# A change to a kernel

A Trainium2 kernel in raw Bass. Each change is traced through the code before it is run; then its result is given, and at the end why.

## The inputs

From the reference program:

~~~python
kernel_name = 'mk_cond_seq_d1_seqx_r2_45b632'
~~~

The reference program's inputs, by name, type and shape:

~~~text
x: float32 [2, 2048, 512]
cond_1024: float32 [2, 512]
L0_cond_Wqkv: float32 [512, 1536]
L0_cond_Wproj: float32 [512, 512]
L0_cond_bproj: float32 [512]
L0_cond_W1: float32 [512, 2048]
L0_cond_b1: float32 [2048]
L0_cond_W2: float32 [2048, 512]
L0_cond_b2: float32 [512]
L0_cond_g1: float32 [512]
L0_cond_be1: float32 [512]
L0_cond_g2: float32 [512]
L0_cond_be2: float32 [512]
L0_cond_Wada: float32 [512, 3072]
L0_cond_bada: float32 [3072]
~~~

## The kernel

This version passes the check below. Parts that the changes do not touch are left out, as marked.

~~~python
from collections import namedtuple
from contextlib import ExitStack
import concourse.bass as bass
from concourse import mybir
F32 = mybir.dt.float32
F32R = mybir.dt.float32r
BF16 = mybir.dt.bfloat16
ACT = mybir.ActivationFunctionType
ALU = mybir.AluOpType
AX = mybir.AxisListType
P = 128
BATCH, SEQ, D = 2, 2048, 512
HEADS, HD = 16, 32
HID = 4 * D
TOK = BATCH * SEQ
KT = D // P
HT = HID // P
CH = 512
NCH = TOK // CH
TT = CH // P
GH = P // HD
NG = BATCH * HEADS // GH
KEYT = SEQ // P
QC = SEQ // CH
# ... lines 25 to 39 left out
class Common:
    def __init__(self, nc, ctx):
        self.sems = ctx
        def sb(name, shape, dt=F32):
            return ctx.enter_context(nc.sbuf_tensor(name, shape, dt))
        def dram(name, shape):
            return nc.dram_tensor(name, shape, F32, kind="Internal").ap()
# ... lines 47 to 54 left out
        self.qk = dram("qk_scratch", (2, 2, D, TOK))
        self.v = dram("v_scratch", (TOK, D))
        self.m = dram("m_scratch", (QC, 2, GH * CH))
        self.o = dram("o_scratch", (NG, P, SEQ))
        self.x2 = dram("x2_scratch", (TOK, D))
        self.xm2 = dram("xm2_scratch", (D, TOK))
        self.gates = dram("gate_scratch", (2 * BATCH * KT, P))
        self.o_stored = [ctx.enter_context(nc.semaphore(f"b_o_stored{u}")) for u in range(2)]
        self.x0_loaded = ctx.enter_context(nc.semaphore("b_x0_loaded"))
        self.x1_loaded = ctx.enter_context(nc.semaphore("b_x1_loaded"))
        self.o_loaded = [ctx.enter_context(nc.semaphore(f"b_o_loaded{n}")) for n in range(3)]
        self.o_hi_ready = ctx.enter_context(nc.semaphore("b_o_hi_ready"))
        self.o_lo_ready = ctx.enter_context(nc.semaphore("b_o_lo_ready"))
        self.xb_ready = ctx.enter_context(nc.semaphore("b_x_with_bias_ready"))
        self.x2_ready = ctx.enter_context(nc.semaphore("b_x2_ready"))
        with ExitStack() as staged:
            self.xn = staged.enter_context(nc.sbuf_tensor("xn", [P, TT, D], F32))
            self.y32 = staged.enter_context(nc.sbuf_tensor("y32", [P, 2, CH], F32))
        self.gate = sb("gate", [P, 2, BATCH, D])
        self.gbias = sb("gbias", [P, BATCH, D])
class Early:
    MROW = GH * TT
    def __init__(self, nc, ctx):
        def sb(name, shape, dt=F32):
            return ctx.enter_context(nc.sbuf_tensor(name, shape, dt))
# ... lines 80 to 105 stand in the diff
        self.plan, self.pooled = plan, pooled
        self.adds, self.released, done = [], [], 0
        for s, (pos, kt) in enumerate(plan.steps):
            chosen = pooled[plan.order[pos]]
            if kt not in chosen:
                self.released.append(done)
            elif kt == chosen[0]:
                self.released.append(done + 1)
            else:
                done += 1
                self.adds.append(s)
                self.released.append(done)
# ... lines 118 to 121 left out
    def first_direct(self, s):
        pos, _ = self.plan.steps[s]
# ... lines 124 to 129 left out
class Plan:
    POOLED = {3: (0, 1, 2, 3, 4, 5, 6, 8, 9, 10, 12, 13), 2: (0, 1, 2, 3, 4, 5, 6, 8, 9), 1: (0, 1, 2, 4, 5), 0: ()}
    POOLED_LAST = {3: (0, 1, 2, 4, 5, 6, 8, 9, 10, 12), 2: (0, 1, 4, 7), 1: (), 0: ()}
    def __init__(self):
        self.order = list(range(QC))[::-1]
        self.steps = [(pos, kt) for pos, c in enumerate(self.order) for kt in range((c + 1) * TT)]
        self.NS = len(self.steps)
        self.NB = self.NS // 2
# ... lines 138 to 140 left out
        self.batch = [[(pos, h, t, kc, min(CH, (c * TT + t + 1) * P - kc * CH))
                       for h in range(GH) for t in range(TT) for kc in range(c + 1)[::-1]]
# ... lines 143 to 155 left out
        self.selects = [s for s in range(self.NS) if self.diagonal(s)]
# ... lines 157 to 160 left out
        span, total, spent, at, passed = sum(weight.values()), sum(price), 0, 0, 0
        self.items, self.items_at = [], {b: [] for b in weight}
        for t in range(FROM, FROM + self.NB):
            b = t if t >= 1 else t + self.NB
            passed += weight[b]
            while at < len(work) and ((spent + price[at] / 2) * span <= passed * total or t == FROM + self.NB - 1):
                self.items_at[b].append((t < 1, len(self.items)))
                self.items.append(work[at])
                spent += price[at]
                at += 1
            if self.normed(b) is not None:
                self.items_at[b].append((t < 1, len(self.items)))
                self.items.append(("norm", self.normed(b)))
# ... lines 174 to 179 left out
        first = [i for d, i in self.items_at[1] if not d]
        self.tail, self.tail_at = self.items[:self.early + len(first)], {b: [] for b in range(1, self.NB + 2)}
        self.tail_at[1] = [(False, i) for i in first]
        rest = [it for it in self.items[len(self.tail):self.items.index(QC - 1)]
                if not self.norm(it) and (isinstance(it, int) or it[0])]
        at = 0
        for b in range(2, self.NB + 2):
            until = len(rest) * min(b - 1, LAST - 1) // (LAST - 1)
            found = rest[at:until]
            at = until
# ... lines 190 to 197 left out
            for it in found:
                self.tail_at[b].append((False, len(self.tail)))
                self.tail.append(it)
        self.readied, self.NR = {True: self.count(self.items), False: self.count(self.tail)}, self.count(self.items)[-1]
    def count(self, items):
        ready = [0]
        for it in items:
            ready.append(ready[-1] + (not self.norm(it)))
# ... lines 206 to 235 left out
    def through(self, pos, more=True):
# ... lines 237 to 246 left out
def phase_qkv(nc, K, E, L, x, cond, wada, bada, vecs, wqkv):
    with ExitStack() as ctx:
        def sb(name, shape, dt=F32):
            return ctx.enter_context(nc.sbuf_tensor(name, shape, dt))
        def pb(name, shape):
            return ctx.enter_context(nc.psum_tensor(name, shape, F32))
        def sem(name):
            return K.sems.enter_context(nc.semaphore(name))
        NT = 3 * D // P
        w_raw, ada, xs, xn, y32, st_v = E.w_raw, E.ada, E.xs, K.xn, K.y32, E.st_v
# ... lines 257 to 307 left out
        E.qk_stored = qk_stored
# ... lines 309 to 322 left out
        E.v_ready, E.last_v = v_ready, xs[:, 1, :, :]
        E.c_ready, E.acc_ready, E.acc_free, E.mx_ready, E.mx_free = c_ready, acc_ready, acc_free, mx_ready, mx_free
        held = sem("a_wait_carrier")
        held_dve = sem("a_dve_wait_carrier")
        def part(w):
# ... lines 328 to 353 left out
        def sync(sp):
# ... lines 355 to 357 left out
            def load_w(w):
                sp.dma_start(w_raw[:, :, part(w)], wqkv[:, part(w)].rearrange("(t p) n -> p t n", p=P)).then_inc(w_loaded[w], 16)
            def load_x(n, u):
                sp.dma_start(xs[:, u, :, :], x[n * CH:(n + 1) * CH, :].rearrange("(t p) d -> p t d", p=P)).then_inc(x_loaded[u], 16)
# ... lines 362 to 365 left out
            for at, v in vecs:
                n = v.shape[0] // P
                sp.dma_start(vrow[at:at + n, :], v.rearrange("(t p) -> t p", p=P)).then_inc(v_loaded, 16)
# ... lines 369 to 409 left out
            sp.dma_start(E.v_sb[:, :, :], K.v[0:SEQ, 0:P].rearrange("(t p) d -> p t d", p=P)).then_inc(v_loaded0, 16)
# ... lines 411 to 414 left out
            sp.dma_start(raw(E.q_st[3 * HD:3 * HD + 2, 0, :, :]),
                         K.m[0, :, :].rearrange("a (h n) -> a h n", h=GH)).then_inc(q_loaded, 16)
            sp.wait_ge(q_loaded, 64)
            sp.wait_ge(v_loaded0, 16)
        def gpsimd(pool):
# ... lines 420 to 429 left out
            for w in (1, 2):
                for t in range(KT):
                    nc.gpsimd.tensor_tensor(w_lo[:, t, part(w)], w_raw[:, t, part(w)], raw(w_hi[:, t, part(w)]), ALU.subtract).then_inc(w_split[w], 1)
            pool.wait_ge(small_pe, 4)
            nc.gpsimd.memset(raw(E.k_st[3 * HD:3 * HD + 2, :, :]), 1.0).then_inc(c_ready, 1)
        def scalar(act):
            def w_high(w):
                act.wait_ge(w_loaded[w], 16)
                nc.scalar.activation(w_hi[:, :, part(w)], w_raw[:, :, part(w)], ACT.Copy).then_inc(w_hi_ready, 1)
# ... lines 439 to 479 left out
        def vector(dve):
# ... lines 481 to 498 left out
            def statistics(n, u):
# ... lines 500 to 506 left out
                nc.vector.tensor_scalar(ve[:, :], mv[:, :, 1], EPS, None, ALU.add).then_inc(var_ready, 1)
            def norm(n, u):
                at = [2]
# ... lines 510 to 520 left out
            def modulate(n, u, t):
                b = n // (NCH // BATCH)
                dve.wait_ge(tp_ready, n * KT + t + 1 + 1)
                nc.vector.tensor_scalar(y32[:, t % 2, :], tp[t % 2][:, :], aff(b, 0, t), aff(b, 1, t),
                                        ALU.mult, ALU.add).then_inc(tp_free, 1)
# ... lines 526 to 544 left out
            def modulation_sum(i):
# ... lines 546 to 551 left out
                else:
                    dve.wait_ge(mod_summed, i - BATCH + 1)
                    nc.vector.scalar_tensor_tensor(out=acc_of, in0=w, scalar=c, in1=acc_of, op0=ALU.mult, op1=ALU.add).then_inc(mod_summed, 1)
# ... lines 555 to 588 left out
            def item(i):
# ... lines 590 to 594 left out
                if kc == L.order[pos]:
                    await_count(dve, held_dve, mx_ready, i + 1)
                    nc.vector.tensor_tensor_reduce(unused[:, bank(i), 0:w], src[:, 0:w], K.mask_row[:, CH - w:], 1.0, LOWEST,
                                                   ALU.add, ALU.max, most).then_inc(mx_free, 1)
# ... lines 599 to 601 left out
                if i == len(L.batch[0]) - 1:
                    dve.wait_ge(mx_free, i + 1)
                    nc.vector.tensor_reduce(E.mcol[:, 0, :], E.part[:, 0, :, :], AX.X, ALU.max).then_inc(mcol_ready, 1)
            def turned(i, m):
                dve.wait_ge(mx_ready, i + 1)
                nc.vector.tensor_scalar(E.m_hi[:, 0, :], m, -1.0, None, ALU.mult).then_inc(m_ready, 1)
# ... lines 608 to 612 left out
            def w_low(w):
                dve.wait_ge(w_hi_ready, w + 1)
                nc.vector.tensor_tensor(w_lo[:, :, part(w)], w_raw[:, :, part(w)], raw(w_hi[:, :, part(w)]), ALU.subtract).then_inc(w_split[w], 1)
# ... lines 616 to 622 left out
            def first_y(t):
                dve.wait_ge(tp_ready, t + 1 + 1)
                nc.vector.tensor_scalar(y32[:, t % 2, :], tp[t % 2][:, :], aff(0, 0, t), aff(0, 1, t),
                                        ALU.mult, ALU.add).then_inc(tp_free, 1)
# ... lines 627 to 644 left out
        def tensor(pe):
# ... lines 646 to 662 left out
            def turn(n, t):
# ... lines 664 to 666 left out
                for s in range(TT):
                    ins = nc.tensor.transpose(tp[t % 2][:, s * P:(s + 1) * P], xn[:, s, t * P:(t + 1) * P], K.ident[:, :])
                ins.then_inc(tp_ready, 1)
            def first_tiles():
                pe.wait_ge(acc_free, KT)
                pe.wait_ge(w_split[0], 1)
                for t in range(KT):
                    pe.wait_ge(xm_ready, 2 * (t + 1))
                    for j in range(KT):
                        cols = slice(j * P, (j + 1) * P)
# ... lines 677 to 682 left out
            def body(n, u, more):
# ... lines 684 to 686 left out
                for j in range(0 if n else KT, NT):
# ... lines 688 to 692 left out
                    for t in range(KT):
                        if j < 2 * KT:
                            cols = slice(j * P, (j + 1) * P)
                            ops = terms(w_hi[:, t, cols], w_lo[:, t, cols], xm_hi[:, u, t, :], xm_lo[:, u, t, :])
                        else:
                            cols = slice((j - 2 * KT) * P, (j - 2 * KT + 1) * P)
                            ops = terms(xm_hi[:, u, t, cols], xm_lo[:, u, t, cols], w_hi[:, t, 2 * D:], w_lo[:, t, 2 * D:])
# ... lines 700 to 706 left out
                        for at in modulated(n, j)[t:t + 1]:
                            modulation(*at)
# ... lines 709 to 712 left out
            def modulation(m, part_of, b):
                if m == part_of == b == 0:
                    pe.wait_ge(mod_summed, KT * KT * BATCH)
                at = 2 * ((m * KT + part_of) * BATCH + b)
                ins = nc.tensor.matmul(misc[:, at:at + 2], mod_acc[:, m, b, part_of * P:(part_of + 1) * P], K.ones[:, 0:2],
                                       start=True, stop=True)
                if at == 2 * ((M1 - M0) * BATCH - 1):
                    ins.then_inc(small_pe, 1)
            def item(i):
# ... lines 722 to 728 left out
                if isinstance(it, int):
                    pe.wait_ge(mcol_ready, 1)
                    nc.tensor.transpose(out[0:E.MROW, 0:P], E.mcol[:, 0, :], K.ident[:, :]).then_inc(mx_ready, 1)
# ... lines 732 to 745 left out
def phase_attention(nc, K, E, L, x, wproj, bproj):
    ROWS, MROWS = 3 * HD, 3 * HD + 2
    BUF = 5
    RING = 3
    SQ = 32
    PREPARE, FIRST_HIGH, FIRST_LOW = 13, 15, 30
    with ExitStack() as ctx:
        def sb(name, shape, dt=F32):
            return ctx.enter_context(nc.sbuf_tensor(name, shape, dt))
        def pb(name, shape):
# ... lines 756 to 762 stand in the diff
        psum_k = sb("psum_k", [P, 2, GH, CH])
        o_raw = sb("o_raw", [P, 2, CH])
        o_sb = sb("o_sb", [P, 2, CH])
        r_turn = sb("r_turn", [P, CH // SQ, SQ])
        r_inv = sb("r_inv", [P, CH // SQ, 1])
        unused = sb("unused", [P, 2 * RING, CH], BF16)
        part, mcol, m_hi, m_lo = E.part, E.mcol, E.m_hi, E.m_lo
# ... lines 770 to 801 left out
        gbias_ready = sem("b_gbias_ready")
        o_loaded, o_hi_ready, o_lo_ready = K.o_loaded, K.o_hi_ready, K.o_lo_ready
        E.item_taken, E.o_copied, E.r_taken = mx_free, o_copied, r_taken
# ... lines 805 to 807 left out
        def st_count(g, tiles):
            return GH * L.NS * g + tiles + 1
        def exp_count(g, tiles):
            return GH * L.NS * g + tiles + 1
        def pv_count(g, steps):
            return L.NS * g + steps + BUF
# ... lines 814 to 821 left out
        def ready_count(g, n, more=True):
# ... lines 823 to 828 left out
        def sync(sp):
            def place(g):
                return g // (HEADS // GH), g % (HEADS // GH)
            def load_k(g, u, kc):
                b, gg = place(g)
                cols = slice(kc * CH, (kc + 1) * CH)
                for row, hl in enumerate((0, 1, 0)):
                    sp.dma_start(raw(k_st[u][row * HD:(row + 1) * HD, :, cols]),
                                 K.qk[1, hl, bass.ds(gg * P, P), bass.ds(b * SEQ + kc * CH, CH)]
                                 .rearrange("(h r) n -> r h n", r=HD)).then_inc(k_loaded[u][kc], 16)
            def load_queries(g, pos, dst, loaded):
                b, gg = place(g)
                for row, hl in enumerate((0, 0, 1)):
                    sp.dma_start(raw(dst[row * HD:(row + 1) * HD, pos % 2, :, :]),
                                 K.qk[0, hl, bass.ds(gg * P, P), bass.ds(b * SEQ + L.order[pos] * CH, CH)]
# ... lines 844 to 846 left out
            def load_v(g, u):
                b, gg = place(g)
                sp.dma_start(v_sb[u][:, :, :],
                             K.v[bass.ds(b * SEQ, SEQ), bass.ds(gg * P, P)].rearrange("(t p) d -> p t d", p=P)).then_inc(v_loaded[u], 16)
            def load_m(pos):
                sp.dma_start(raw(q_st[ROWS:MROWS, pos % 2, :, :]),
                             K.m[pos, :, :].rearrange("a (h n) -> a h n", h=GH)).then_inc(q_loaded[pos % 2], 16)
            def store_m_load_q(g, pos):
                load_queries(g, pos, q_st, q_loaded)
                await_count(sp, held, m_ready, 2 * (QC * g + pos + 1))
                for hl, t in enumerate((m_hi, m_lo)):
# ... lines 858 to 862 left out
            def steps_done(g, pos):
                await_count(sp, held, st_ready, st_count(g, GH * (L.last[pos] + 1)))
# ... lines 865 to 885 left out
            def body(g, u, after, more):
# ... lines 887 to 903 left out
                else:
                    load_o(0)
                steps_done(g, 0)
                store_m_load_q(g, 2)
                jobs_done(g, 3, more)
                if more:
                    load_qx(g + 1, 1)
                else:
                    sp.wait_ge(p_ready, BATCH)
                    load_x(0, K.x0_loaded)
                store_o(g, 0)
# ... lines 915 to 920 stand in the diff
                    jobs_done(g, 0, more)
                    load_qx(g + 1, 2)
                    steps_done(g, 2)
                    store_m_load_q(g + 1, 0)
# ... lines 925 to 936 stand in the diff
            def load_x(n, loaded):
                sp.dma_start(E.xs_c[n][:, :, :], x[n * CH:(n + 1) * CH, :].rearrange("(t p) d -> p t d", p=P)).then_inc(loaded, 16)
            def load_projection():
                sp.dma_start(E.p_raw[:, :, :], wproj.rearrange("(t p) n -> p t n", p=P)).then_inc(p_loaded, 16)
                sp.dma_start(K.gate[:, :, :, :].rearrange("p w b d -> p (w b d)"),
                             K.gates.rearrange("(a r) n -> a (r n)", a=1).broadcast_to([P, 2 * BATCH * D])).then_inc(gates_loaded, 16)
                for b in range(BATCH):
                    sp.dma_start(K.gbias[:, b, :], bproj.rearrange("(a n) -> a n", a=1).broadcast_to([P, D])).then_inc(gates_loaded, 16)
# ... lines 945 to 948 left out
        def gpsimd(pool):
# ... lines 950 to 953 left out
            def select(g, s):
                n, m = L.selects.index(s), L.mid(s)
                await_count(pool, held_pool, exp_done, exp_count(g, GH * (s + 1)))
                tri = prob[:, s % BUF, :, m:m + P]
                nc.gpsimd.affine_select(out=tri, in_=tri, compare_op=ALU.is_ge, fill=0.0, base=0,
                                        pattern=[[0, GH], [1, P]], channel_multiplier=-1).then_inc(masked, 1)
            def add(g, s, more):
# ... lines 961 to 964 left out
                pool.wait_ge(exp_done, exp_count(g, GH * (s + 1)))
# ... lines 966 to 972 left out
                    src = dst
                nc.gpsimd.tensor_tensor(dst, src, prob[:, s % BUF, :, m:], ALU.add).then_inc(pool_added, 1)
            def body(g, u, after, more):
                for s in range(L.NS):
                    if s in L.selects:
                        select(g, s)
                    if s - 1 in L.sums[more].adds:
# ... lines 980 to 988 stand in the diff
            per_group(nc.gpsimd, body)
        def scalar(act):
            act.sem_inc(exp_done, 1)
            act.sem_inc(o_done, 2)
            act.sem_inc(o_copied, 1)
            def exps(g, s, more):
                m = L.mid(s)
# ... lines 996 to 998 left out
                for h in range(GH):
                    n = GH * s + h
                    act.wait_ge(st_ready, st_count(g, n + 1))
                    nc.scalar.activation(prob[:, s % BUF, h, m:], st[n % RING][:, m:], ACT.Exp, scale=SCALE).then_inc(exp_done, 1)
            def weights_high(b):
                act.wait_ge(p_ready, b + 1)
                for half in range(2):
                    tiles = slice(2 * half, 2 * half + 2)
                    nc.scalar.activation(E.p_hi[b][:, tiles, :], E.p_full[b][:, tiles, :], ACT.Copy).then_inc(p_hi_ready, 1)
            def o_high(n):
# ... lines 1009 to 1011 left out
                for t in range(KT):
                    nc.scalar.activation(E.o_hi[n][:, t, :], E.o_in[n][:, t, :], ACT.Copy).then_inc(o_hi_ready, 1)
# ... lines 1014 to 1017 left out
            def body(g, u, after, more):
                for b in range(1, L.NB + 1):
                    for s in (2 * b, 2 * b + 1):
                        if s < L.NS:
                            exps(g, s, more)
                        elif more:
                            exps(g + 1, s - L.NS, more)
# ... lines 1025 to 1033 left out
        def vector(dve):
# ... lines 1035 to 1038 left out
            def item(g, pre, ready, it, bank, spare):
# ... lines 1040 to 1044 left out
                most = part[:, pos % 2, h * TT + t, kc:kc + 1]
                if it is L.batch[pos][0] and QC * g + pos >= 2:
                    dve.wait_ge(mcol_ready, QC * g + pos - 1)
                if kc == L.order[pos]:
                    await_count(dve, held_dve, mx_ready, ready + 1)
                    nc.vector.tensor_tensor_reduce(spare[:, 0:w], bank[:, 0:w], K.mask_row[:, CH - w:], 1.0, LOWEST,
                                                   ALU.add, ALU.max, most).then_inc(mx_free, 1)
# ... lines 1052 to 1054 left out
                if it is L.batch[pos][-1]:
                    dve.wait_ge(mx_free, pre + 1 + 2)
                    nc.vector.tensor_reduce(mcol[:, pos % 2, :], part[:, pos % 2, :, 0:L.order[pos] + 1],
                                            AX.X, ALU.max).then_inc(mcol_ready, 1)
            def with_bias():
                dve.wait_ge(K.x0_loaded, 16)
                dve.wait_ge(gbias_ready, 1)
                for s in range(TT):
                    nc.vector.tensor_tensor(E.xs_c[0][:, s, :], K.gbias[:, 0, :], E.xs_c[0][:, s, :], ALU.add).then_inc(K.xb_ready, 1)
            def residual(ready, s, bank):
                dve.wait_ge(mx_ready, ready + 1)
                dve.wait_ge(K.xb_ready, s + 1)
                nc.vector.tensor_tensor(E.xs_c[0][:, s, :], bank[:, :], E.xs_c[0][:, s, :], ALU.add).then_inc(K.x2_ready, 1)
                dve.wait_ge(K.x2_ready, s + 1)
                dve.sem_inc(mx_free, 1)
            def turn(g, ready, pos, bank):
# ... lines 1071 to 1073 left out
                m = bank[0:E.MROW, 0:P]
                nc.vector.tensor_scalar(m_hi[:, pos % 2, :], m, -1.0, None, ALU.mult).then_inc(m_ready, 1)
                dve.wait_ge(m_ready, 2 * n + 1)
                nc.vector.scalar_tensor_tensor(out=m_lo[:, pos % 2, :], in0=m, scalar=-1.0, in1=raw(m_hi[:, pos % 2, :]),
# ... lines 1078 to 1103 left out
            def body(g, u, after, more):
                for b in range(1, L.NB + 1):
                    if not more and L.projected(b) and L.projected(b)[0] == 0:
                        with_bias()
# ... lines 1108 to 1120 left out
            def gate_weights(b):
                dve.wait_ge(gates_loaded, 16 * (1 + BATCH))
                dve.wait_ge(p_loaded, 16)
                for t in range(KT):
                    ins = nc.vector.tensor_tensor(E.p_full[b][:, t, :], E.p_raw[:, t, :], K.gate[:, 0, b, :], ALU.mult)
                ins.then_inc(p_ready, 1)
            def gate_bias():
                nc.vector.tensor_tensor(K.gbias[:, :, :], K.gbias[:, :, :], K.gate[:, 0, :, :], ALU.mult).then_inc(gbias_ready, 1)
            def weights_low(b):
                dve.wait_ge(p_hi_ready, 2 * b + 2)
                nc.vector.tensor_tensor(E.p_lo[b][:, :, :], E.p_full[b][:, :, :], raw(E.p_hi[b][:, :, :]), ALU.subtract).then_inc(p_split, 1)
# ... lines 1132 to 1135 left out
        def tensor(pe):
            pe.sem_inc(st_ready, 1)
            pe.sem_inc(pv_done, BUF)
            def item(g, u, it, out, free):
                pe.wait_ge(mx_free, free)
                if isinstance(it, int):
                    pe.wait_ge(mcol_ready, QC * g + it + 1)
                    nc.tensor.transpose(out[0:E.MROW, 0:P], mcol[:, it % 2, :], K.ident[:, :]).then_inc(mx_ready, 1)
# ... lines 1144 to 1151 left out
            def stream_items(g, u, b, more, at):
                found = L.stream(b, more)
                for rank, (d, i) in enumerate(found):
                    it = L.queue(more)[i]
                    if L.slot(rank, len(found)) in at and not L.norm(it) and not L.project(it):
                        turned = (d + L.group(0, it)) % 2
                        item(L.group(g + d, it), 1 - u if turned else u, it, mx[i % RING], item_count(g + d, i))
            def scores(g, u, s, between=lambda h: None):
# ... lines 1160 to 1163 left out
                for h in range(GH):
                    n = GH * s + h
# ... lines 1166 to 1169 left out
            def product(g, u, s, more):
# ... lines 1171 to 1177 left out
                pe.wait_ge(exp_done, exp_count(g, GH * (s + 1)))
                if L.diagonal(s):
                    pe.wait_ge(masked, mask_count(g, L.selects.index(s) + 1))
                for h in range(GH):
                    rows = slice(h * HD, (h + 1) * HD)
                    ins = nc.tensor.matmul(o_ps[rows, m:], v_sb[u][:, kt, rows], prob[:, s % BUF, h, m:],
                                           start=(kt == 0), stop=end)
                if L.sums[more].direct(s):
# ... lines 1186 to 1188 left out
                    for h in range(GH):
# ... lines 1190 to 1194 left out
            def total(g, s, pos, more):
# ... lines 1196 to 1200 left out
                pe.wait_ge(pool_added, add_count(g, n))
                for h in range(GH):
                    ins = nc.tensor.matmul(r_ps[h * HD:(h + 1) * HD, :], K.ones[:, 0:HD], psum_k[:, pos % 2, h, :],
                                           start=False, stop=True)
                ins.then_inc(r_ready, 1)
            def project(g, s, i, t):
                out, cols = mx[i % RING], slice(s * P, (s + 1) * P)
# ... lines 1208 to 1217 stand in the diff
                    ins.then_inc(mx_ready, 1)
            def body(g, u, after, more):
                for b in range(1, L.NB + 1):
                    share = None if more else L.projected(b)
                    if share and b == L.NB:
                        for t in range(KT):
                            project(g, *share, t)
                    for e in range(2):
                        s = 2 * b + e
                        def between(h):
                            stream_items(g, u, b, more, (GH * e + h,))
                            if share and h % 2 == 0:
                                project(g, *share, 2 * e + h // 2)
                        if s < L.NS:
                            scores(g, u, s, between)
                        elif more:
                            if not after:
                                pe.wait_ge(ones_ready, 1)
                            scores(g + 1, 1 - u, s - L.NS, between)
                    for s in (2 * b - 2, 2 * b - 1):
                        product(g, u, s, more)
            def first_items(s):
                def between(h):
                    if s == h == 0:
                        pe.wait_ge(E.acc_free, 3 * KT * NCH + 4)
                    for i in range(L.begun, L.early):
                        if L.slot(i - L.begun, L.early - L.begun) == GH * s + h and not L.norm(L.items[i]):
# ... lines 1245 to 1255 left out
def phase_project_mlp(nc, K, E, L, x, w1, w2, b2, out):
    with ExitStack() as ctx:
        def sb(name, shape, dt=F32):
            return ctx.enter_context(nc.sbuf_tensor(name, shape, dt))
        def over(*parts):
            with ExitStack() as staged:
                return [staged.enter_context(nc.sbuf_tensor(name, shape, dt)) for name, shape, dt in parts]
        def pb(name, shape):
            return ctx.enter_context(nc.psum_tensor(name, shape, F32))
        def sem(name):
            return K.sems.enter_context(nc.semaphore(name))
        OB = 3
        PIECE = CH
        NP = HID // PIECE
        LAG = 2
# ... lines 1271 to 1277 stand in the diff
            *((f"{n}2", TILE, F32R) for n in ("w1_lo", "w2_hi", "w2_lo")), ("w2_lo3", TILE, F32R))
        sb("shared", [P, 15, KT, CH])
        first = [sb(f"{n}0", TILE, F32R) for n in ("w1_hi", "w1_lo", "w2_hi", "w2_lo")]
        w1_hi, w1_lo = [first[0], at[1], w1_hi2, w1_hi3], [first[1], at[0], at[4], w1_lo3]
        w2_hi, w2_lo = [first[2], at[3], at[5], w2_hi3], [first[3], at[2], at[6], at[7]]
        gbias = sb("m_gbias", [P, BATCH, D])
        xm_hi = sb("m_xm_hi", TILE, F32R)
        xm_lo = sb("m_xm_lo", TILE, F32R)
        ms = sb("m_xs", [P, TT, D])
        g32 = sb("m_g32", [P, 2, CH])
        gated = sb("m_gated", [P, 2, D])
        bst = sb("p_bst", [P, TT, 6])
        mv = sb("p_mv", [P, TT, 2])
        ve = sb("p_ve", [P, TT])
        sd = sb("p_sd", [P, TT])
        rstd = sb("p_rstd", [P, TT])
        tmp = sb("p_tmp", [P, TT])
        tp = [pb(f"p_tp{i}", [P, CH]) for i in range(2)]
        acc = [pb(f"p_acc{i}", [P, D]) for i in range(TT)]
# ... lines 1297 to 1300 left out
        o_loaded, x_loaded = K.o_loaded, [K.x0_loaded, K.x1_loaded]
        hi_ready = sem("p_hi_ready")
        lo_ready = sem("p_lo_ready")
        xb_ready, x2_ready = K.xb_ready, K.x2_ready
# ... lines 1305 to 1314 left out
        w_hi_ready = sem("m_w_hi_ready")
# ... lines 1316 to 1334 left out
        def staged(i):
            return ms[:, i % 2 * 2:i % 2 * 2 + 2, :]
        def piece(i, w1_part, w2_part):
            half = slice(i % 2 * 2, i % 2 * 2 + 2)
            return (w1_part if i % 4 < 2 else w2_part)[i // 4][:, half, :]
        def sync(sp):
            def load_o(n):
                b = batch(n)
                if b:
                    for u in range(2):
                        sp.wait_ge(K.o_stored[u], 16 * 2 * NG)
                cols = slice((n % (NCH // BATCH)) * CH, (n % (NCH // BATCH) + 1) * CH)
                sp.dma_start(o_in[n % OB][:, :, :], K.o[b * KT:(b + 1) * KT, :, cols].rearrange("g p n -> p g n")).then_inc(o_loaded[n % OB], 16)
            def load_x(n):
                sp.dma_start(xs[n % 2][:, :, :], x[n * CH:(n + 1) * CH, :].rearrange("(t p) d -> p t d", p=P)).then_inc(x_loaded[n % 2], 16)
# ... lines 1350 to 1352 left out
            def load_piece(i):
# ... lines 1354 to 1358 left out
                sp.dma_start(staged(i), src.rearrange("(t p) n -> p t n", p=P)).then_inc(w_loaded[i % 2], 16)
            def load_xm(n):
                sp.dma_start(xr[:, :, :], K.xm2[:, n * CH:(n + 1) * CH].rearrange("(t p) n -> p t n", p=P)).then_inc(xm_loaded, 16)
            def load_x2(n):
                sp.dma_start(ms[:, :, :], K.x2[n * CH:(n + 1) * CH, :].rearrange("(t p) d -> p t d", p=P)).then_inc(m_loaded, 16)
            for b in range(BATCH):
                sp.dma_start(gbias[:, b, :], b2.rearrange("(a n) -> a n", a=1).broadcast_to([P, D])).then_inc(b_loaded, 16)
            sp.wait_ge(x2_ready, TT)
            load_o(OB)
            store_x2(0)
            for n in range(NCH):
                if n + 2 < NCH:
                    sp.wait_ge(xn_ready, TT * (n + 1))
                    sp.wait_ge(x2_stored[n % 2], 16 * (n // 2) + 16)
                    load_x(n + 2)
                if n < 6:
                    load_piece(n)
                if n + OB + 1 < NCH:
                    sp.wait_ge(acc_ready, TT * (n + 1))
                    load_o(n + OB + 1)
# ... lines 1379 to 1405 left out
        def gpsimd(pool):
            def low(n):
                if n >= OB:
                    pool.wait_ge(xn_ready, TT * (n - OB + 1))
                for t in range(KT):
                    pool.wait_ge(hi_ready, KT * (n - 2) + t + 1)
                    nc.gpsimd.tensor_tensor(o_lo[n % OB][:, t, :], o_in[n % OB][:, t, :], raw(o_hi[n % OB][:, t, :]),
                                            ALU.subtract).then_inc(lo_ready, 1)
            def with_bias(n):
# ... lines 1415 to 1422 stand in the diff
                    low(n + OB)
                with_bias(n + 2)
        def scalar(act):
            def high(n):
                act.wait_ge(o_loaded[n % OB], 16 * (n // OB + 1))
                for t in range(KT):
                    nc.scalar.activation(o_hi[n % OB][:, t, :], o_in[n % OB][:, t, :], ACT.Copy).then_inc(hi_ready, 1)
            def std(n):
# ... lines 1431 to 1440 left out
            def weight_high(i):
                act.wait_ge(w_loaded[i % 2], 16 * (i // 2 + 1))
                nc.scalar.activation(piece(i, w1_hi, w2_hi), staged(i), ACT.Copy).then_inc(w_hi_ready, 1)
            def tile(n, j):
# ... lines 1445 to 1447 left out
                                     bias=K.vcol[:, V_B1 + j:V_B1 + j + 1]).then_inc(hid_free, 1)
                act.wait_ge(hid_free, HT * n + j + 1 + HB)
                if j >= 4:
                    act.wait_ge(used, (HT - 1) * n + j - 3)
                elif n:
                    act.wait_ge(sum_ready, TT * n)
                nc.scalar.activation(g_hi[:, j % 4, :], g32[:, j % 2, :], ACT.Copy).then_inc(g_hi_ready, 1)
# ... lines 1455 to 1462 stand in the diff
                    modulate(n, t)
                if n == 0:
                    act.wait_ge(y_ready, KT + 2)
                    xm_high(0, y[:, 0, :, :])
                std(n + 1)
                if n + OB + 1 < NCH:
                    high(n + OB + 1)
# ... lines 1470 to 1486 left out
            xm_high(1, xr)
            for n in range(1, NCH):
                for j in range(HT):
                    tile(n, j)
                if n < NCH - 1:
                    act.wait_ge(xm_loaded, 16 * (n + 1))
                    xm_high(n + 1, xr)
        def vector(dve):
# ... lines 1495 to 1499 left out
            def residual(n):
                for t in range(TT):
                    dve.wait_ge(xb_ready, TT * n + t + 1)
                    dve.wait_ge(acc_ready, TT * (n - 1) + t + 1)
                    nc.vector.tensor_tensor(xs[n % 2][:, t, :], acc[t][:, :], xs[n % 2][:, t, :], ALU.add).then_inc(x2_ready, 1)
            def statistics(n):
# ... lines 1506 to 1512 left out
                nc.vector.tensor_scalar(ve[:, :], mv[:, :, 1], EPS, None, ALU.add).then_inc(var_ready, 1)
            def norm(n):
# ... lines 1515 to 1518 left out
                for t in range(TT):
                    nc.vector.tensor_scalar(xn[:, t, :], xs[n % 2][:, t, :], mv[:, t, 0:1], rstd[:, t:t + 1],
                                            ALU.subtract, ALU.mult).then_inc(xn_ready, 1)
            def weight_low(i):
                dve.wait_ge(w_hi_ready, i + 1)
                nc.vector.tensor_tensor(piece(i, w1_lo, w2_lo), staged(i), raw(piece(i, w1_hi, w2_hi)), ALU.subtract).then_inc(w_split, 1)
            def tile(n, j):
                dve.wait_ge(g_hi_ready, HT * n + j + 1)
                nc.vector.tensor_tensor(g_lo[:, j % 4, :], g32[:, j % 2, :], raw(g_hi[:, j % 4, :]),
# ... lines 1528 to 1532 left out
            def add_bias(n, s):
                dve.wait_ge(m_loaded, 16 * (n + 1))
                nc.vector.tensor_tensor(ms[:, s, :], gbias[:, batch(n), :], ms[:, s, :], ALU.add).then_inc(xb2_ready, 1)
            def finish(n):
                for s in range(TT):
# ... lines 1538 to 1541 left out
                    nc.vector.tensor_tensor(ms[:, s, :], gated[:, s % 2, :], ms[:, s, :], ALU.add).then_inc(out_ready, 1)
# ... lines 1543 to 1550 left out
            link(nc.vector.tensor_tensor(gbias[:, :, :], gbias[:, :, :], K.gate[:, 1, :, :], ALU.mult))
# ... lines 1552 to 1581 left out
        def tensor(pe):
            def project(n, s):
# ... lines 1584 to 1589 left out
                for t in range(KT):
                    if s == 0:
                        if n == 1:
                            pe.wait_ge(K.o_lo_ready, KT + t + 1)
# ... lines 1594 to 1669 left out
def build(nc, x, cond, wqkv, wproj, bproj, w1, b1, w2, b2, g1, be1, g2, be2, wada, bada, out):
# ... lines 1671 to 1673 left out
    with ExitStack() as ctx:
        K = Common(nc, ctx)
# ... lines 1676 to 1682 left out
        def _(sp):
# ... lines 1684 to 1687 left out
        def _(pool):
# ... lines 1689 to 1692 left out
        def _(act):
# ... lines 1694 to 1697 left out
        def _(dve):
# ... lines 1699 to 1702 left out
        def _(pe):
# ... lines 1704 to 1710 left out
def kernel(**inputs):
# ... lines 1712 to 1717 left out
    for name in _INS:
        a = _np.ascontiguousarray(inputs[name])
        arrays[f"in_{name}_dram"] = a
        args.append(nc.dram_tensor(f"in_{name}_dram", a.shape, _mybir.dt.from_np(a.dtype), kind="ExternalInput").ap())
    for i, (shape, dtype) in enumerate(_OUTS):
        dt = _mybir.dt.from_np(_np.dtype(dtype))
        args.append(nc.dram_tensor(f"out_{i}_dram", shape, dt, kind="ExternalOutput").ap())
# ... lines 1725 to 1727 left out
~~~

## The check

Each version is built for the chip and then run in the instruction-level simulator with its race detector on. The run must end, and the outputs must be finite and agree with the reference within bounds. A version can fail by a data race, a semaphore race, a deadlock, NaN or inf, wrong values, a read of memory that it has not written, or a refusal by the build. The simulator fills memory that was never written with NaN and refuses most reads of bytes that still belong to an earlier tile.

## Change 1, to the kernel above

~~~diff
--- before.py
+++ after.py
@@ -80,26 +80,27 @@
         def over(*parts):
             with ExitStack() as staged:
                 return [staged.enter_context(nc.sbuf_tensor(name, shape, dt)) for name, shape, dt in parts]
+        self.maxima_end = self.MROW * QC * 2 + self.MROW * 2 + 2 * P * 2
+        self.part = sb("part", [P, 2, self.MROW, QC])
+        self.mcol = sb("mcol", [P, 2, self.MROW])
+        self.m_hi = sb("m_hi", [self.MROW, 2, P], F32R)
+        self.m_lo = sb("m_lo", [self.MROW, 2, P], F32R)
         self.w_raw, self.ada, _, self.st_v, self.xs = over(
             ("w_raw", [P, KT, 3 * D], F32), ("ada", [P, KT, 2 * D], F32), ("rest_of_qx", [P, 4 * CH], F32),
             ("st_v", [P, TT, D], F32), ("xs", [P, 2, TT, D], F32))
         self.mod_raw, self.mod_acc = over(("mod_raw", [P, KT, KT, D], F32), ("mod_acc", [P, KT, BATCH, D], F32))
         at = over(*((f"{n}{b}", [P, KT, D], F32R) for b in range(BATCH) for n in ("p_hi", "p_lo")),
-                  *((n, [P, KT, CH], F32R) for n in ("o_lo0", "o_hi0", "under_x0", "o_lo1", "o_hi1", "o_lo2", "o_hi2")))
+                  *((n, [P, KT, CH], F32R) for n in ("o_lo0", "o_hi0", "under_x0", "o_lo1", "o_hi1")))
         self.p_hi, self.p_lo = at[0:4:2], at[1:4:2]
-        self.o_hi, self.o_lo = [at[5], at[8], at[10]], [at[4], at[7], at[9]]
+        self.o_hi, self.o_lo = [at[5], at[8]], [at[4], at[7]]
         at = over(*((n, [P, KT, D], F32) for n in ("under_p_hi0", "p_full0", "under_p_hi1", "p_full1", "o_in0", "under_o_hi0", "x0",
-                                                   "o_in1", "under_o_hi1", "o_in2", "under_o_hi2", "x1")))
-        self.p_full, self.o_in, self.xs_c = at[1:4:2], [at[4], at[7], at[9]], [at[6], at[11]]
+                                                   "o_in1")))
+        self.p_full, self.o_in, self.xs_c = at[1:4:2], [at[4], at[7]], [at[6]]
         _, self.p_raw = over(("under_p_raw", [P, 6, KT, D], F32), ("p_raw", [P, KT, D], F32))
         self.k_st = sb("k_st0", [P, GH, SEQ], F32R)
         self.qx_st = sb("qx_st", [P, 2, GH, CH], F32R)
         self.v_sb = sb("v_sb0", [P, KEYT, P])
         self.q_st = sb("q_st", [P, 2, GH, CH], F32R)
-        self.part = sb("part", [P, 2, self.MROW, QC])
-        self.mcol = sb("mcol", [P, 2, self.MROW])
-        self.m_hi = sb("m_hi", [self.MROW, 2, P], F32R)
-        self.m_lo = sb("m_lo", [self.MROW, 2, P], F32R)
         self.v_stored = ctx.enter_context(nc.semaphore("a_v_stored"))
 class Sums:
     def __init__(self, plan, pooled):
@@ -756,7 +757,17 @@
             return ctx.enter_context(nc.psum_tensor(name, shape, F32))
         def sem(name):
             return K.sems.enter_context(nc.semaphore(name))
+        with ExitStack() as staged:
+            split = staged.enter_context(nc.sbuf_tensor("k_split1", [P, GH, SEQ], F32R))
+        with ExitStack() as staged:
+            whole = staged.enter_context(nc.sbuf_tensor("k_whole1", [P, GH, SEQ], F32))
         k_st = [E.k_st, sb("k_st1", [P, GH, SEQ], F32R)]
+        quarter = [slice(c * CH, (c + 1) * CH) for c in range(QC)]
+        E.o_hi.append(split[:, :, quarter[0]])
+        E.o_lo.append(split[:, :, quarter[1]])
+        E.o_in.append(whole[:, :, quarter[1]])
+        E.xs_c.append(whole[:, :, quarter[2]])
+        E.xn_c = whole[:, :, quarter[3]]
         qx_st, q_st = E.qx_st, E.q_st
         v_sb = [E.v_sb, sb("v_sb1", [P, KEYT, P])]
         prob = sb("prob", [P, BUF, GH, CH])
@@ -915,6 +926,8 @@
                 stored_o(g, 0)
                 steps_done(g, 1)
                 store_m_load_q(g, 3)
+                if not more:
+                    load_x(1, K.x1_loaded)
                 store_o(g, 1)
                 stored_o(g, 1)
                 if more:
@@ -925,12 +938,10 @@
                 else:
                     steps_done(g, 2)
                     load_o(1)
+                    load_o(2)
                 store_o(g, 2)
                 stored_o(g, 2)
                 if not more:
-                    steps_done(g, QC - 1)
-                    load_o(2)
-                    load_x(1, K.x1_loaded)
                     store_o(g, QC - 1)
             def load_o(n):
                 sp.dma_start(E.o_in[n][:, :, :], K.o[0:KT, :, n * CH:(n + 1) * CH].rearrange("g p n -> p g n")).then_inc(o_loaded[n], 16)
@@ -980,9 +991,16 @@
                         add(g, s - 1, more)
                     if not more and 0 <= s - FIRST_LOW < KT:
                         o_low(0, s - FIRST_LOW)
+                    if not more and s >= L.NS - TT:
+                        with_bias(s - L.NS + TT)
                 if not more:
                     for t in range(KT):
                         o_low(1, t)
+            def with_bias(s):
+                pool.wait_ge(K.x1_loaded, 16)
+                pool.wait_ge(gbias_ready, 1)
+                pool.wait_ge(K.xb_ready, TT)
+                nc.gpsimd.tensor_tensor(E.xs_c[1][:, s, :], K.gbias[:, 0, :], E.xs_c[1][:, s, :], ALU.add).then_inc(K.xb_ready, 1)
             def o_low(n, t):
                 pool.wait_ge(o_hi_ready, KT * n + t + 1)
                 nc.gpsimd.tensor_tensor(E.o_lo[n][:, t, :], E.o_in[n][:, t, :], raw(E.o_hi[n][:, t, :]), ALU.subtract).then_inc(o_lo_ready, 1)
@@ -1208,10 +1226,10 @@
                 if s == t == 0:
                     pe.wait_ge(p_hi_ready, 2)
                     pe.wait_ge(p_split, 1)
-                    pe.wait_ge(o_hi_ready, KT)
-                    pe.wait_ge(o_lo_ready, KT)
                 if t == 0:
                     pe.wait_ge(mx_free, item_count(g, i))
+                if s == 0:
+                    pe.wait_ge(o_lo_ready, t + 1)
                 for k, (a, c) in enumerate(terms(E.o_hi[0][:, t, cols], E.o_lo[0][:, t, cols], E.p_hi[0][:, t, :], E.p_lo[0][:, t, :])):
                     ins = nc.tensor.matmul(out[:, :], a, c, start=(t == 0 and k == 0), stop=(t == KT - 1 and k == 2))
                 if t == KT - 1:
@@ -1271,7 +1289,9 @@
         HB = 2
         TILE = [P, KT, CH]
         o_hi, o_lo, o_in, xs = E.o_hi, E.o_lo, E.o_in, E.xs_c
-        _, xn, y = over(("kept", [P, 12, KT, D], F32), ("p_xn", [P, TT, D], F32), ("p_y", [P, 2, KT, CH], F32))
+        sb("under_maxima", [P, E.maxima_end])
+        xn = E.xn_c
+        _, y = over(("kept", [P, 13, KT, D], F32), ("p_y", [P, 2, KT, CH], F32))
         g_hi, g_lo, w1_hi3, w1_lo3, xr, w2_hi3, w1_hi2, *at = over(
             ("m_g_hi", TILE, F32R), ("m_g_lo", TILE, F32R), ("w1_hi3", TILE, F32R), ("w1_lo3", TILE, F32R), ("m_xr", TILE, F32),
             ("w2_hi3", TILE, F32R), ("w1_hi2", TILE, F32R), *((f"{n}1", TILE, F32R) for n in ("w1_lo", "w1_hi", "w2_lo", "w2_hi")),
@@ -1415,8 +1435,6 @@
                 pool.wait_ge(x_loaded[n % 2], 16 * (n // 2 + 1))
                 for t in range(TT):
                     nc.gpsimd.tensor_tensor(xs[n % 2][:, t, :], K.gbias[:, batch(n), :], xs[n % 2][:, t, :], ALU.add).then_inc(xb_ready, 1)
-            pool.wait_ge(xb_ready, TT)
-            with_bias(1)
             low(2)
             for n in range(NCH - 2):
                 if n + OB < NCH:
@@ -1455,8 +1473,8 @@
             def xm_high(n, src):
                 for t in range(KT):
                     nc.scalar.activation(xm_hi[:, t, :], src[:, t, :], ACT.Copy).then_inc(xm_hi_ready, 1)
+            high(2)
             std(0)
-            high(2)
             high(OB)
             for n in range(NCH - 2):
                 for t in range(KT):
~~~

### Trace

1. The diff in order.
- `Early`: `part`, `mcol`, `m_hi`, `m_lo` move in front of the k/q tiles. `o_hi2`, `o_lo2`, `o_in2`, `x1` leave the `over` lists. `maxima_end` is new.
- Attention allocation: `split` and `whole` alias `k_st1`. Its column quarters become `o_hi[2]` (0), `o_lo[2]`/`o_in[2]` (1), `xs_c[1]` (2), `xn_c` (3).
- Attention sync: `load_x(1)` follows `store_m_load_q(g, 3)`, `load_o(2)` follows `load_o(1)`, and `steps_done(g, QC - 1)` goes.
- Pool: `with_bias(s)` is added at the last four steps, on `x1_loaded`, `gbias_ready`, `xb_ready`.
- PE `project`: the `o_hi_ready`/`o_lo_ready` totals become a per-tile `o_lo_ready`.
- MLP: `under_maxima` is added, `xn` becomes `E.xn_c`, `kept` grows to 13. Pool's `with_bias(1)` goes. `high(2)` precedes `std(0)`.

2. Does `maxima_end` match? `MROW` = 16. `part` is 2\*16\*4 = 128 words, `mcol` 32, `m_hi` and `m_lo` 256 each: 672. `maxima_end` = 128 + 32 + 512 = 672, or 2688 bytes. The bases agree.

3. Attention layout in KiB after the maxima: `k_st0` 0-32, `qx_st` 32-48, `v_sb0` 48-56, `q_st` 56-72, `k_st1` 72-104, `v_sb1` 104-112, `prob` 112-152, `psum_k` 152-168, `o_raw` 168-172, `o_sb` 172-176, `r_turn` 176-178, then `r_inv` and `unused`. `split` and `whole` are released before `k_st1` is taken, so they share its bytes. The lists regain lengths 3, 3, 3 and 2. In the shortened second list, indices 4, 6, 7 are `o_in0`, `x0`, `o_in1`.

4. Is a quarter of `k_st1` overwritten early? The last group is g = 7, u = 1. `order` = [3,2,1,0], giving steps 0-15, 16-27, 28-35, 36-39. Quarter 3 is last read at pos 0, quarter 2 at pos 1, quarter 1 at pos 2. `load_x(1)` follows `steps_done(g, 1)`, and `load_o(2)` follows `steps_done(g, 2)`. `store_m_load_q(g, 3)` waits for the final m, so the maxima jobs are over. Quarter 0 is written by `high(2)` on ScalarE, after its exps waited on `st_ready` through step 39. This closes.

5. Pool's bias at s = 36..39. DVE adds four to `xb_ready`, and Pool adds only after `pool.wait_ge(K.xb_ready, TT)`, so `residual`'s waits for 1..4 are met by DVE alone. Can Pool's block form a cycle? `POOLED_LAST[0]` is empty. DVE's `with_bias` comes with the first projected share, while the last visible special case is b = 20. If the four shares take four consecutive batches the first is b = 17, whose PE work uses products 32 and 33. The lines of `projected` are left out, but the only later Pool product needed is masking for steps 37-39. Operands are SBUF, legal for Pool. No cycle appears in the printed lines.

6. `project`: at s = 0 each t waits `o_lo_ready` t+1. Pool's `o_low` first waits `o_hi_ready`, so the high half is covered. Pool's four increments for chunk 0 are in order. It closes.

7. MLP start. `high(2)` waits `o_loaded[2]`. Pool's `low(2)` waits `hi_ready` 1..4 and subtracts in place in quarter 1. With `with_bias(1)` moved, `xb_ready` still reaches 8. The removed wait on `xb_ready` belonged only to that block. It closes.

8. MLP layout after `under_maxima`: `shared` 0-120, `first` 120-152, `m_gbias` 152-156, `m_xm_hi` and `m_xm_lo` 156-172, `m_xs` (`ms`) 172-180. Before the change these sat 2688 bytes lower relative to `prob`, `psum_k` and `o_sb`, since the maxima lay under the attention tiles but not here. Every overlap has shifted, so each early writer needs a recheck.

9. `m_gbias` is written first, by SP's DMA. It lies on `psum_k[:, 0]`, last used for pos 2, since pos 3 has no adds. SP has passed `stored_o(g, 2)`, so this closes if that helper waits as named.

10. `load_piece(0)` writes `staged(0)` = `ms[:, 0:2, :]`, 172-176 KiB: now exactly both halves of `o_sb`. Before, relative to that base, `ms` half 0 was 172-176 and `o_sb` ran from 174.6 to 178.6 with its second half starting at 176.6. Only the first half was touched, and `stored_o(g, 2)` covered it. Now 174-176 is `o_sb[:, 1]`, by the pos % 2 pattern the source of the final `store_o(g, QC - 1)`.

11. Does anything order that store's read before `load_piece(0)`? SP after `store_o(g, QC - 1)`: the two `gbias` loads, `sp.wait_ge(x2_ready, TT)`, `load_o(OB)` (batch 0, so `if b:` is false), `store_x2(0)`, waits on `xn_ready` and `x2_stored[0]`, `load_x(2)`, `load_piece(0)`. The wait `sp.wait_ge(K.o_stored[u], 16 * 2 * NG)` first comes with `load_o(4)`, which stands after `load_piece(0)` in trip n = 0. Piece 1, trip n = 1, is therefore covered, and piece 0 is not. Does another DMA's semaphore help? The Trainium skill's DMA page says completion is not FIFO per issuing engine, and that the completion semaphore is the ordering a kernel author has. `x2_stored[0]` counts `store_x2(0)`, not the `o_sb` store. The body of `store_o` is left out (in lines 865-885) and that of `load_piece` partly (lines 1354-1358), so a wait there cannot be excluded. The printed lines show none, and the old layout did not need one.

12. A second place: weight pieces 6 and 7 use `w2_hi[1]` = `at[3]` (slot 10) and `w2_lo[1]` = `at[2]` (slot 9). Slots 9 and 10 used to hold only `o_lo2` and `o_hi2`, last read at chunk 5. They now hold heads 0 and 1 of `k_st1`, hence also tiles 0 and 1 of `x1` and `xn`, which live until chunk 7 is stored and transposed. Waits guarding the old contents would fall short for a late `x2_stored[1]`. The conversions of pieces 6 and 7 are left out, so this stays open.

13. Space: the MLP gains 2.6 KiB. Visible tiles are 188 + 2.6 KiB, plus 12 KiB of gate and bias, about 203 KiB before the small tiles and the left-out constants. The Trainium skill gives about 208 KiB usable. The total cannot be formed, and a refusal is a lesser risk.

14. Weighing. The attention side is consistently ordered. The weakest access is the DMA of weight piece 0 into bytes 174-176 KiB, which the final output store may still be reading, with `o_stored` awaited only afterwards. The strided aliasing under pieces 6 and 7 is a second candidate of the same kind. Both depend partly on left-out lines. The forecast is a data race reported by the detector, with a pass as the alternative if those lines carry the waits.

Verdict before the run: it fails with a data race (chance of passing: 44 in 100).

### Result

The version failed with a data race.

~~~text
RaceCondition: Single-core race (core 0)
READ(k_whole1) without proper synchronization with prior op WRITE(w2_hi1) which is Activation instruction #1524, but this READ is only synchronized with Activation instructions through #1522.
Prior Instruction I-5926 : ACT Activation wait:S[m_w_loaded1]>=64 out=[dt.float32r@w2_hi1_set+1024:[[2048, 128], [1, 1024]]] in=[dt.float32@m_xs_set+1024:[[2048, 128], [1, 1024]], 0, 1, 0] func=ActivationFunctionType.Copy  update:S[m_w_hi_ready]++1
Current Instruction I-22278 :  PE Matmult out=[dt.float32@p_tp0_set+128:[[512, 128], [1, 128]]] in=[dt.float32@ident_set:[[128, 128], [1, 128]], dt.float32@k_whole1_set+3840:[[8192, 128], [1, 128]]] start_tensor_calc=True stop_tensor_calc=True is_transpose=True tile_size=(128, 128) tile_position=(0, 0) 
~~~

## Trying a fix

Step 12 found it: `m_w_loaded1` at 64 is piece 7, whose write of `w2_hi1` +1024 covers `x1` and `xn` tile 1, and PE reads `k_whole1` +3840, `xn` tile 1. Slot 11 repeats the slip for piece 9. Slots 9 to 12 need pieces 10 onward.

~~~diff
--- before.py
+++ after.py
@@ -1293,12 +1293,13 @@
         xn = E.xn_c
         _, y = over(("kept", [P, 13, KT, D], F32), ("p_y", [P, 2, KT, CH], F32))
-        g_hi, g_lo, w1_hi3, w1_lo3, xr, w2_hi3, w1_hi2, *at = over(
-            ("m_g_hi", TILE, F32R), ("m_g_lo", TILE, F32R), ("w1_hi3", TILE, F32R), ("w1_lo3", TILE, F32R), ("m_xr", TILE, F32),
-            ("w2_hi3", TILE, F32R), ("w1_hi2", TILE, F32R), *((f"{n}1", TILE, F32R) for n in ("w1_lo", "w1_hi", "w2_lo", "w2_hi")),
-            *((f"{n}2", TILE, F32R) for n in ("w1_lo", "w2_hi", "w2_lo")), ("w2_lo3", TILE, F32R))
+        g_hi, g_lo, w2_hi1, w2_lo1, xr, w1_lo2, w1_hi2, *at = over(
+            ("m_g_hi", TILE, F32R), ("m_g_lo", TILE, F32R), ("w2_hi1", TILE, F32R), ("w2_lo1", TILE, F32R), ("m_xr", TILE, F32),
+            ("w1_lo2", TILE, F32R), ("w1_hi2", TILE, F32R), *((f"{n}1", TILE, F32R) for n in ("w1_lo", "w1_hi")),
+            *((f"{n}3", TILE, F32R) for n in ("w1_hi", "w1_lo", "w2_hi")),
+            *((f"{n}2", TILE, F32R) for n in ("w2_hi", "w2_lo")), ("w2_lo3", TILE, F32R))
         sb("shared", [P, 15, KT, CH])
         first = [sb(f"{n}0", TILE, F32R) for n in ("w1_hi", "w1_lo", "w2_hi", "w2_lo")]
-        w1_hi, w1_lo = [first[0], at[1], w1_hi2, w1_hi3], [first[1], at[0], at[4], w1_lo3]
-        w2_hi, w2_lo = [first[2], at[3], at[5], w2_hi3], [first[3], at[2], at[6], at[7]]
+        w1_hi, w1_lo = [first[0], at[1], w1_hi2, at[2]], [first[1], at[0], w1_lo2, at[3]]
+        w2_hi, w2_lo = [first[2], w2_hi1, at[5], at[4]], [first[3], w2_lo1, at[6], at[7]]
         gbias = sb("m_gbias", [P, BATCH, D])
         xm_hi = sb("m_xm_hi", TILE, F32R)
~~~

Pieces 6 to 9 move to slots 2, 3 and 5, last read by the projections that pieces 4 and 5 must already await for slots 7 and 8. Slots 9 to 12 receive only pieces 10 to 15, likely behind the old guards for `x1` in slot 11 and `xn` in slot 12. Space is unchanged. The risks are left-out guards that do not carry over between engines, and a left-out use of a renamed tile; both look small. Chance of passing: 82 in 100.

The patched version passed the check.

The pass confirms that moving `w2_hi1` and `w2_lo1` out of slots 9 and 10 cures the reported fault in the simulator; it was not run on a chip. No wait is added and nothing of the change is given up. "Slot 11 repeats the slip" and "need pieces 10 onward" guess, for slot 11, at left-out waits: the move of `w1_lo2` out of slot 11 may be unneeded.

## Why change 1 failed

The rule comes from the message and the Trainium skill's architecture page: engines run independently, and unsynchronised accesses to one memory are a hazard, so a write over live data has to be ordered behind its last reader.

Before the change `xn` sat in slot 12 (`kept` of 12), clear of slot 10. A chip could be harmed: weights could replace normalised activations before the transpose.

The trace in hindsight. The forecast was right. It was reached mainly by a wrong cause: step 11 ranked first the load of piece 0 over `o_sb`, while the reported pair is the one step 12 left open. Step 12 found the slots, pieces and live `xn`.

Step 11, "piece 0 is not": the patched version leaves those bytes and that sync code unchanged and passes, so the pair is ordered after all. Step 8, "Every overlap has shifted": slots 0 to 8 against `p_hi0` to `o_hi1` did not. Step 9, "last used for pos 2, since pos 3 has no adds": `POOLED_LAST[1]`, which is chunk 1 at pos 2, is empty too, so if that table governs the last group, as step 5 takes it to, `psum_k[:, 0]` is last used there for pos 0. Step 12, "used to hold only `o_lo2` and `o_hi2`": slot 9 also held `o_in2`.

Step 5's cycle check and step 13's total rested on left-out lines; the pass settles both.

To carry over. When a buffer moves to other bytes, such as strided quarters of a larger tile, list every later tile laid over any part of it, and check that each such write is ordered behind the last reader of the new contents; an order behind the readers of the old contents alone may not be enough.
